# A change to a kernel

A Trainium2 kernel in raw Bass. Each change is traced through the code before it is run; then its result is given, and at the end why.

## The kernel

This version passes the check below. Parts that the changes do not touch are left out, as marked.

~~~python
from contextlib import ExitStack
import numpy as np
import concourse.bass as bass
from concourse import mybir
from concourse.alu_op_type import AluOpType as ALU
ACT = mybir.ActivationFunctionType
AX = mybir.AxisListType
F32 = mybir.dt.float32
BF16 = mybir.dt.bfloat16
I32 = mybir.dt.int32
B = 64
NI, NT = 16, 77
N = NI + NT
TOK = B * N
# ... lines 15 to 25 left out
UB = 4
UT = UB * N
ST = 124
SUB = UT // ST
UNITS = B // UB
S, R, M, H, G = 8, 16, 64, 32, 64
E = S * M
TN = 496
TILES = TOK // TN
TSUB = TN // ST
EB, KH = M // 16, H // 8
PAIRS = S // 2
# ... lines 38 to 41 left out
ZROWS = 6 * R + 3
# ... lines 43 to 67 left out
def wait(eng, sem, value):
    if isinstance(value, int) and value <= 0:
        return
    eng.wait_ge(sem, value)
def dve_gated(tile, duo, piece=1):
    before = sum(d < duo for d in DVE_DUOS)
# ... lines 74 to 76 left out
    before = sum(1 if d in POOL_DUOS else 2 for d in range(duo))
# ... lines 78 to 97 left out
def build(nc, t):
    with ExitStack() as ctx:
        def sem(name):
            return ctx.enter_context(nc.semaphore(name))
        def sb(name, shape, dt=F32):
            return ctx.enter_context(nc.sbuf_tensor(name, shape, dt))
        h0 = nc.dram_tensor("h0_scratch", (TOK, D), F32, kind="Internal").ap()
        h1d = nc.dram_tensor("h1_scratch", (TOK, D), F32, kind="Internal").ap()
# ... lines 106 to 111 stand in the diff
        b2p = sb("b2_pad", [128, PAIRS, 32])
        g1w = sb("g1w", [128, G])
        g1b = sb("g1b", [G, 1])
        g2w = sb("g2w", [G + 1, D])
        arena = sb("arena", [128, ARENA])
        class Carver:
            def __init__(self, start=0, end=ARENA):
                self.at, self.end = start, end
# ... lines 120 to 132 left out
        ring = ctx.enter_context(nc.psum_tensor("ring", [128, RING, 512], F32))
        code_bank = ctx.enter_context(nc.psum_tensor("code", [128, 512], F32))
        pair0, pair1 = ring[:, 0:2], ring[:, 2:4]
# ... lines 136 to 142 left out
        w2f = cr(128, [EB, S, KH * R])
# ... lines 144 to 172 left out
        b2f = c1(128, [PAIRS, R])
# ... lines 174 to 184 left out
        cbd = cl(128, [E])
        c2 = Carver(0, LATE)
        wv = c2(128, [CH, UT])
        wsq = c2(128, [CH, UT])
        wpi = c2(128, [CH, UT])
# ... lines 190 to 200 left out
        xT = {k: c2(DH2, [2, UT]) for k in "AG"}
        w2pi = c2(128, [CH, UT])
# ... lines 203 to 221 left out
        h1 = c2(ST, [SUB, D])
        zf = c2(128, [UT])
        zr = c2(128, [UT])
        zh = c2(128, [3, UT], BF16)
        sc = c2(ST, [SUB, S, M + 8])
        v8 = c2(ST, [SUB, S, 8])
        v4 = c2(ST, [SUB, S, 8])
        mr = c2(ST, [SUB, S, M + 8])
# ... lines 230 to 238 stand in the diff
        c3 = Carver()
        gst = c3(128, [2, PAIRS, TN])
        zst = c3(ZROWS, [2, PAIRS, TN], BF16)
        assert c3.at <= attended_end
        hid = c3(128, [2, 2, TN])
        gated = c3(128, [SPACES, PAIRS, TN])
        comb = c3(128, [TN])
# ... lines 246 to 251 stand in the diff
        s_w1f, s_w2f, s_b2f = sem("w1_raw_loaded"), sem("w2_raw_loaded"), sem("b2_raw_loaded")
        s_const = sem("pool_constants")
        s_cstd = sem("dve_constants")
        s_zero = sem("constants_zeroed")
        s_wc, s_ws = sem("w1_cast_to_part"), sem("w1_rest_taken")
        s_bc = sem("b2_placed")
        s_w2c = sem("w2_placed")
        s_stack = sem("w1_stack_written")
# ... lines 260 to 289 left out
        s_pb = sem("pi_spread")
        s_prs, s_pip = sem("pi_sum_recip"), sem("pi_placed")
        s_wpi, s_rsc = sem("w_pi"), sem("pi_scale_copied")
        s_w2pi = sem("w2_pi")
        s_dt, s_ds, s_dm, s_na = sem("dots_summed"), sem("dots_scaled"), sem("dots_negated"), sem("neg_attn")
        s_o, s_hp, s_h1, s_h1d = sem("attended"), sem("out_product"), sem("h1_ready"), sem("h1_stored")
        s_z, s_zf, s_z1, s_zr, s_z2, s_z3, s_zd = (sem("z_product"), sem("z_copied"), sem("z_part1"), sem("z_rest"),
# ... lines 297 to 304 stand in the diff
        s_ones = sem("one_rows_set")
        s_hp1, s_hid = sem("hidden_product"), sem("hidden_gelu")
        s_gat, s_pg = sem("hidden_gated"), sem("hidden_gated_by_pool")
        s_code, s_comb = sem("chunk_decoded"), sem("code_copied")
        s_f1, s_y1, s_f2, s_out = sem("g1_product"), sem("g1_gelu"), sem("g2_product"), sem("out_added")
        s_h1l, s_od = sem("h1_loaded"), [sem("out_stored0"), sem("out_stored1")]
        def wait_apart(eng, *waits):
            held = [(sm, v if isinstance(v, int) else eng.to_reg(v)) for sm, v in waits]
            if any(not isinstance(v, int) for _, v in held):
                eng.wait_ge(s_const, 1)
            for sm, v in held:
                wait(eng, sm, v)
        def duo_banks(duo):
            low = bank_of((duo, 0))
            assert duo not in WRAPS
            return ring[:, low:low + 2, 0:TN]
        def duo_bank(duo, k):
            return ring[:, bank_of((duo, k)), 0:TN]
        def gt_bank(s):
            return (banks[0], banks[1], pair1[:, 1])[s]
        def chunk(s, hb, k):
            return (s * KH + k) * EB + hb
        h0_b = h0.rearrange("(b n) d -> b n d", b=B)
        h0_u = h0.rearrange("(u s p) d -> u p s d", s=SUB, p=ST)
        h1_u = h1d.rearrange("(u s p) d -> u p s d", s=SUB, p=ST)
# ... lines 330 to 335 stand in the diff
            return ap.rearrange("p (e k m h) -> p e k h m", e=EB, k=KH, m=16)[:, e]
        def stacked(ap, e):
            return ap.rearrange("p (k h e m) -> p e k h m", e=EB, k=KH, m=16)[:, e]
# ... lines 339 to 345 stand in the diff
            eng.wait_ge(s_idma[0], 16 * 4)
            eng.wait_ge(s_idma[1], 16 * 4)
            eng.wait_ge(s_ws, 2)
            eng.wait_ge(s_bc, 1)
            eng.wait_ge(s_w2c, 1)
        def has(u):
            return not isinstance(u, int) or 0 <= u < UNITS
        def stage2_over(eng):
            eng.wait_ge(s_stack, 16 * 9)
            wait(eng, s_h1d, 16 * UNITS)
# ... lines 356 to 361 stand in the diff
            sp.dma_start(widx, t["word_ids"]).then_inc(s_ix, 16)
            sp.dma_start(rowidx, t["row_index"]).then_inc(s_tf, 16)
            early, late = slice(0, EARLY), slice(EARLY, B * NT)
            sp.dma_start(small_ids[:, early], t["small_ids"][:, early]).then_inc(s_tf, 16)
            sp.dma_start(pos_ids[:, early], t["pos_ids"][0:1, early].to_broadcast([128, EARLY])).then_inc(s_tf, 16)
            sp.dma_start(wpos, t["w_pos"]).then_inc(s_tf, 16)
            sp.wait_ge(s_pad, 1)
            sp.dma_start(wsmall[0:SMALL], t["w_small"]).then_inc(s_tf, 16)
            sp.dma_start(tgam, t["gamma"][0:1, :].to_broadcast([TT, D])).then_inc(s_gb, 16)
            sp.dma_start(tbet, t["beta"][0:1, :].to_broadcast([TT, D])).then_inc(s_gb, 16)
            sp.dma_start(small_ids[:, late], t["small_ids"][:, late]).then_inc(s_tl, 16)
            sp.dma_start(pos_ids[:, late],
                         t["pos_ids"][0:1, late].to_broadcast([128, B * NT - EARLY])).then_inc(s_tl, 16)
# ... lines 375 to 377 left out
            for s in range(S):
# ... lines 379 to 388 left out
            sp.dma_start(bout, t["b_out"][0:1, :].to_broadcast([ST, D])).then_inc(s_w2l, 16)
# ... lines 390 to 394 left out
            for s in range(S):
                sp.dma_start(cbd[R * s:R * s + R, M * s:M * s + M], t["ct"][R * s:R * s + R]).then_inc(s_w2l, 16)
            def store_text(jj, par):
                wait_apart(sp, (s_to, jj + 1))
                for bb in range(4):
                    dst = h0_b[16 * bb:16 * bb + 16, bass.ds(NI + 7 * jj, 7), :]
# ... lines 401 to 405 left out
            w2_from = t["w2"].rearrange("(m g a) (s e x) -> a e g m s x", m=16, a=2, s=S, e=EB)
# ... lines 407 to 424 left out
            def store_codes(u):
                wait_apart(sp, (s_z3, u + 1))
                for p in range(3):
                    sp.dma_start(zq[p, :, bass.ds(u * UT, UT)], zh[:, p]).then_inc(s_zd, 16)
            def store_gates(u):
                wait_apart(sp, (s_gc, SUB * (u + 1)))
                sp.dma_start(gq_w[:, :, bass.ds(u * UT, UT)], gh).then_inc(s_gd, 16)
# ... lines 432 to 437 stand in the diff
                if has(i + 1):
                    load_x0(i + 1)
                if has(i - 3):
                    store_gates(i - 3)
                if has(i - 2):
# ... lines 443 to 448 stand in the diff
            for i in range(4):
                pass_sp(i)
            for i in range(4, UNITS - 1):
                pass_sp(i)
            pass_sp(UNITS - 1)
            pass_sp(UNITS)
            def load_codes(tile, half):
                for i in range(6):
                    sp.dma_start(zst[R * i:R * i + R, half],
                                 zq_r[ZP[i], half, :, :, bass.ds(tile * TN, TN)]).then_inc(s_zl[half], 16)
            def load_gates(tile, o):
                for h in range(2):
                    sp.dma_start(gst[64 * h:64 * h + 64, o],
                                 gq_r[o, :, :, bass.ds(tile * TN, TN)]).then_inc(s_gl[o], 16)
            sp.wait_ge(s_h1, UNITS)
            sp.wait_ge(s_zd, 48 * (UNITS - 1))
            sp.wait_ge(s_gd, 16 * (UNITS - 2))
            load_codes(0, 0)
            load_gates(0, 0)
            pass_sp(UNITS + 1)
            load_codes(0, 1)
            load_gates(0, 1)
            pass_sp(UNITS + 2)
            stage2_over(sp)
# ... lines 473 to 478 stand in the diff
            def store_out(tile, par):
                wait_apart(sp, (s_out, TSUB // 2 * (tile + 1)))
                sp.dma_start(out_t[tile], outt[:, par]).then_inc(s_od[par], 16)
            load_h1(0)
            load_bias(0)
            for par in range(2):
                sp.sem_inc(s_od[par], 16)
# ... lines 486 to 508 left out
        def _(pool):
            p_ = nc.gpsimd
            p_.iota(iota_i, pattern=[[0, 1]], base=0, channel_multiplier=1).then_inc(s_const, 1)
            p_.memset(ones_row, 1.0)
            p_.memset(mhalf, -0.5).then_inc(s_const, 1)
            def gather(jj, par):
                wait_apart(pool, (s_emb, jj - 1))
                p_.tensor_copy(wnow[:, par], widx[:, bass.ds(4 * jj, 4)]).then_inc(s_wnow, 1)
                wait_apart(pool, (s_wnow, jj + 1))
                for bb in range(4):
                    p_.indirect_dma_start(
                        word[:, par, bb], None, t["w_word"],
                        bass.IndirectOffsetOnAxis(ap=wnow[:, par, bb:bb + 1], axis=0)).then_inc(s_word[par], 16)
            def text_rstd(jj):
                wait_apart(pool, (s_tmv, jj + 1))
                p_.tensor_scalar_add(tve, tmv[:, :, 1], EPS_TXT).then_inc(s_tve, 1)
                pool.wait_ge(s_tve, jj + 1)
                p_.tensor_tensor(trs, tve, mhalf, ALU.pow).then_inc(s_trs, 1)
# ... lines 527 to 530 left out
            p_.affine_select(out=ident[:], in_=ident[:], compare_op=ALU.not_equal, fill=1.0, base=0,
# ... lines 532 to 534 left out
            p_.affine_select(out=maskh, in_=maskh, compare_op=ALU.is_ge, fill=0.0, base=0,
                             pattern=[[128, CH], [-64, HEADS]], channel_multiplier=1).then_inc(s_c2, 1)
            pool.wait_ge(s_c2, 1)
            p_.affine_select(out=maskh, in_=maskh, compare_op=ALU.is_ge, fill=0.0, base=63,
# ... lines 539 to 541 left out
            for b in range(UB):
# ... lines 543 to 545 left out
                p_.affine_select(out=v, in_=v, compare_op=ALU.not_equal, fill=1.0, base=-32 * b,
# ... lines 547 to 557 left out
            p_.memset(lsel, 0.0)
            p_.memset(pis, 0.0)
            p_.memset(mh2, -0.5).then_inc(s_c2, 1)
            pool.wait_ge(s_c2, 7)
            def rstd(k, u, eps):
                wait_apart(pool, (s_mv[k], u + 1), (s_xn[k], u))
                p_.tensor_scalar_add(ve[k], mv[k][:, :, 1], eps).then_inc(s_ve[k], 1)
                pool.wait_ge(s_ve[k], u + 1)
                p_.tensor_tensor(rs[k], ve[k], mh2, ALU.pow).then_inc(s_rs[k], 1)
            def z_rest(u):
                pool.wait_ge(s_z1, u + 1)
                p_.tensor_tensor(zr, zf, zh[:, 0], ALU.subtract).then_inc(s_zr, 1)
            def z_part3(u):
                pool.wait_ge(s_z2, u + 1)
                p_.tensor_tensor(zh[:, 2], zr, zh[:, 1], ALU.subtract).then_inc(s_z3, 1)
            def shift(u, s):
                pool.wait_ge(s_v8, SUB * u + s + 1)
# ... lines 575 to 586 stand in the diff
            def attended(u, c):
                if c == 0:
                    pool.wait_ge(s_na, u + 1)
                    pool.wait_ge(s_w2pi, CH * (u + 1))
                o = wpi[:, c].rearrange("p (b n) -> p b n", b=UB)
                p_.tensor_tensor(o, o, natt[:, c].unsqueeze(2).to_broadcast([128, UB, N]), ALU.mult).then_inc(s_o, 1)
            def residual_biased(u):
                pool.wait_ge(s_xr, 16 * (u + 1))
                wait(pool, s_h1, u)
                p_.tensor_tensor(xb, xr, bout.unsqueeze(1).to_broadcast([ST, SUB, D]), ALU.add).then_inc(s_xb, 1)
            def pass_pool(i):
# ... lines 598 to 607 left out
                    z_rest(g)
                for c in range(CH):
                    if has(b):
                        attended(b, c)
                    if has(g):
                        if c == 0:
                            shift(g, 0)
                        if c == 3:
# ... lines 616 to 628 stand in the diff
            rstd("A", 0, EPS_LN)
            for i in range(4):
                pass_pool(i)
            for i in range(4, UNITS - 1):
                pass_pool(i)
            for i in range(UNITS - 1, UNITS + 2):
                pass_pool(i)
            stage2_over(pool)
            pool.wait_ge(s_ones, 1)
            p_.memset(y1[G:G + 1], 1.0).then_inc(s_ones, 1)
            def gate_duo(tile, duo):
                quad, block, k, j = parts(duo)
                if duo == first_pool[block // EB]:
                    pool.wait_ge(s_gl[block // EB], 32 * (tile + 1))
                if first_of_quad(duo, POOL_DUOS):
                    wait(pool, s_code, QUADS * tile + quad - SPACES + 1)
                pool.wait_ge(s_hid, banks_gelu(tile, duo))
# ... lines 646 to 653 stand in the diff
                    gate_duo(tile, duo)
                    if duo == BIAS_AFTER and not first:
                        add_bias(tile - 1)
            pool_tile(0, True)
            for tile in range(1, TILES):
                pool_tile(tile, False)
            add_bias(TILES - 1)
        @block.scalar
        def _(act):
            a_ = nc.scalar
            def image(k):
                act.wait_ge(s_ips, k + 1)
                wait(act, s_idma[k % 2], 16 * (k // 2))
                a_.copy(img[:, k % 2], banks[k % 2][:, 0:D]).then_inc(s_iev, 1)
                act.wait_ge(s_iev, k + 1)
                act.dma_start(h0_b[8 * k:8 * k + 8, 0:NI, :], img[:, k % 2]).then_inc(s_idma[k % 2], 16)
            def mean_off(jj):
                act.wait_ge(s_tneg, jj + 1)
                wait(act, s_tmul, jj - 1)
                for bb in range(4):
                    last = a_.activation(tnorm[:, jj % 2, bb], emb[:, jj % 2, D * bb:D * bb + D], ACT.Identity,
                                         bias=tneg[:, bb:bb + 1])
                last.then_inc(s_xm, 1)
            def b2_placed():
                for o in range(2):
                    rows = slice(64 * o, 64 * o + 64)
                    last = a_.copy(b2p[rows, :, 16 * o:16 * o + 16], b2f[rows])
                last.then_inc(s_bc, 1)
            for jj in range(JJ):
# ... lines 683 to 689 left out
                if jj == 7:
                    act.wait_ge(s_w1f, 16 * (S + 1))
                    for e in range(EB):
                        a_.copy(stacked(w1h[:, 0], e), units_first(w1f, e))
                    a_.copy(b1h[:, 0].rearrange("p (h x) -> p h x", h=8),
# ... lines 695 to 698 left out
                if jj == 8:
                    act.wait_ge(s_w2f, 16 * 2 * EB * EB)
                    w2v = w2f.rearrange("p g (j o) (k r) -> p g o j k r", o=2, r=R)
                    w2o = w2p[:].rearrange("p (j o k g) c -> p g o j k c", j=PAIRS, o=2, k=KH)
                    for g in range(EB):
                        for o in range(2):
                            last = a_.copy(w2o[:, g, o, :, :, 16 * o:16 * o + 16], w2v[:, g, o])
                    last.then_inc(s_w2c, 1)
                if jj == 9:
                    act.wait_ge(s_ws, 1)
                    a_.copy(w1h[:, 1], w1r)
                    a_.copy(b1h[:, 1], b1r).then_inc(s_wc, 1)
            stage1_over(act)
            def norm(k, u, src):
                act.wait_ge(s_nb[k], u + 1)
                wait(act, s_tp[k], u)
                for s in range(SUB):
                    last = a_.activation(xn[k][:, s], src[:, s], ACT.Identity, bias=nb[k][:, s:s + 1],
                                         scale=rs[k][:, s:s + 1])
                last.then_inc(s_xn[k], 1)
            def copy_xT(k, u):
                act.wait_ge(s_tp[k], u + 1)
                a_.copy(xT[k], ring[0:DH2, 4:6, 0:UT]).then_inc(s_xt_[k], 1)
            def w_copy(u, c):
                act.wait_ge(s_wp, CH * u + c + 1)
                wait(act, s_w2pi, CH * (u - 1) + c + 1)
                src = pair0[:, c % 2, 0:UT]
                a_.copy(wv[:, c], src).then_inc(s_wv, 1)
                for b in range(UB):
                    last = a_.activation(wsq[:, c, N * b:N * b + N], src[:, N * b:N * b + N], ACT.Square,
                                         accum_out=n2[:, c, b:b + 1])
                last.then_inc(s_wsq, 1)
            def copy_bias(u):
# ... lines 732 to 737 stand in the diff
                wait(act, s_z3, u)
                a_.copy(zf, pair1[:, 1, 0:UT]).then_inc(s_zf, 1)
                a_.copy(zh[:, 0], pair1[:, 1, 0:UT]).then_inc(s_z1, 1)
            def z_part2(u):
                act.wait_ge(s_zr, u + 1)
                a_.copy(zh[:, 1], zr).then_inc(s_z2, 1)
            def scores_copy(u, s):
                act.wait_ge(s_sp, SUB * u + s + 1)
                wait(act, s_mr, SUB * u)
                wait(act, s_sd, SUB * u)
                a_.copy(sc[:, s, :, 0:M], banks[2][0:ST, :].rearrange("p (a b) -> p a b", a=S)).then_inc(s_sc, 1)
            def logits_exp(u):
                act.wait_ge(s_lm, u + 1)
                a_.activation(pe_, lg, ACT.Exp, bias=nmax, accum_out=psm).then_inc(s_pe, 1)
            def pi_placed(u):
                act.wait_ge(s_pi, u + 1)
                wait(act, s_pb, CH * u)
                for b in range(UB):
                    rows = slice(32 * b, 32 * b + 32)
                    last = a_.copy(pis[rows, b, 0:N], pi[rows])
                last.then_inc(s_pip, 1)
            def scores_exp(u, s):
# ... lines 760 to 765 stand in the diff
                    wait(act, s_gd, 16 * u)
                    wait(act, s_bp, u)
                a_.copy(gh[:, :, ST * s:ST * s + ST],
                        gt_bank(s)[:, 0:4 * ST].rearrange("p (a b) -> p a b", a=4)).then_inc(s_gc, 1)
            def stack_w1():
                for i in range(6):
                    act.dma_start(w1s[R * i:R * i + R].rearrange("r (s x) -> r s x", s=S),
                                  w1h[:, WP[i]]).then_inc(s_stack, 16)
                for p in range(3):
                    act.dma_start(w1s[6 * R + p:6 * R + p + 1], b1h[:, p]).then_inc(s_stack, 16)
            def pass_act(i):
# ... lines 777 to 787 left out
                for c in range(CH):
                    if has(a):
                        w_copy(a, c)
                    if has(g):
                        if c < SUB:
                            scores_copy(g, c)
                        if c == 1:
                            z_part2(g)
                            scores_exp(g, 0)
                        if c == 4:
# ... lines 798 to 805 stand in the diff
                    pi_placed(a)
                if has(a + 1):
                    norm("A", a + 1, x0)
                if has(g):
                    gates_copy(g, 1)
                    gates_copy(g, 2)
            norm("A", 0, x0)
            for i in range(4):
                if i == 2:
                    act.wait_ge(s_stack, 16 * 9)
                pass_act(i)
            for i in range(4, UNITS - 1):
                pass_act(i)
# ... lines 819 to 824 stand in the diff
            def gelu(tile, duo):
                if duo in DVE_DUOS:
                    for k in range(2):
                        act.wait_ge(s_hp1, 2 * (DUOS * tile + duo) + k + 1)
                        product = duo_bank(duo, k)
                        a_.activation(product, product, ACT.Gelu_apprx_tanh).then_inc(s_hid, 1)
                    return
# ... lines 832 to 834 left out
                if duo in WRAPS:
                    for k in range(2):
                        product = duo_bank(duo, k)
                        last = a_.activation(to_pool[:, k], product, ACT.Gelu_apprx_tanh)
                    last.then_inc(s_hid, 1)
                else:
                    product = duo_banks(duo)
                    a_.activation(to_pool, product, ACT.Gelu_apprx_tanh).then_inc(s_hid, 1)
            def copy_code(tile):
                act.wait_ge(s_code, QUADS * (tile + 1))
                a_.copy(comb, code_bank[:, 0:TN]).then_inc(s_comb, 1)
            def gelu_out(tile):
                act.wait_ge(s_f1, tile + 1)
                a_.activation(y1[0:G], ring[0:G, bank_of(("f1", 0)), 0:TN], ACT.Gelu_apprx_tanh,
# ... lines 849 to 863 left out
        def _(dve):
# ... lines 865 to 870 left out
            v_.memset(ident[:], 0.0)
# ... lines 872 to 880 left out
            def onehots(jj, par):
                wait(dve, s_tps, jj - 1)
                v_.tensor_scalar(ohp[:, par].rearrange("p a b -> p (a b)"), pos_ids[:, bass.ds(jj * 448, 448)],
                                 iota_f, None, ALU.is_equal)
                v_.tensor_scalar(ohs[0:SMALL, par].rearrange("p a b -> p (a b)"), small_ids[:, bass.ds(jj * 448, 448)],
                                 rowidx, None, ALU.is_equal).then_inc(s_oh, 1)
            def scaled(jj, par):
                dve.wait_ge(s_xm, jj + 1)
                dve.wait_ge(s_trs, jj + 1)
                for bb in range(4):
                    last = v_.scalar_tensor_tensor(out=tmul[:, bb], in0=tnorm[:, par, bb], scalar=trs[:, bb:bb + 1],
                                                   in1=tgam, op0=ALU.mult, op1=ALU.mult)
                last.then_inc(s_tmul, 1)
            def shifted(jj, par):
                dve.wait_ge(s_tmul, jj + 1)
                wait(dve, s_todma[par], use_count(jj, par))
                v_.tensor_tensor(tout[:, par], tmul, tbet.unsqueeze(1).to_broadcast([TT, 4, D]),
                                 ALU.add).then_inc(s_to, 1)
# ... lines 899 to 902 left out
            def text_step(jj, par):
# ... lines 904 to 911 left out
                v_.tensor_tensor(emb[:, par].rearrange("p (a b) -> p a b", a=2),
                                 (pair0, pair1)[par][0:TT, :, 0:2 * D],
                                 word[:, par].rearrange("p (a b) d -> p a (b d)", a=2), ALU.add).then_inc(s_emb, 1)
# ... lines 915 to 927 left out
                v_.tensor_scalar(tneg, tmv[:, :, 0], -1.0, None, ALU.mult).then_inc(s_tneg, 1)
# ... lines 929 to 945 left out
            v_.tensor_tensor(b1r.rearrange("p (h x) -> p h x", h=8), b1f.rearrange("p e (m h) -> p h (e m)", h=8),
                             b1h[:, 0].rearrange("p (h x) -> p h x", h=8), ALU.subtract)
            for e in range(EB):
                last = v_.tensor_tensor(stacked(w1r, e), units_first(w1f, e), stacked(w1h[:, 0], e), ALU.subtract)
# ... lines 950 to 955 left out
            v_.tensor_tensor(b1h[:, 2], b1r, b1h[:, 1], ALU.subtract)
            v_.tensor_tensor(w1h[:, 2], w1r, w1h[:, 1], ALU.subtract).then_inc(s_ws, 1)
# ... lines 958 to 961 left out
            v_.memset(sc[:, :, :, M:M + 8], SENTINEL)
# ... lines 963 to 965 left out
            dve.wait_ge(s_w2l, 16 * (6 + UB + S))
# ... lines 967 to 975 left out
            def mean_term(k, u):
                dve.wait_ge(s_rs[k], u + 1)
                wait(dve, s_xn[k], u)
                v_.scalar_tensor_tensor(out=nb[k], in0=mv[k][:, :, 0], scalar=-1.0, in1=rs[k],
                                        op0=ALU.mult, op1=ALU.mult).then_inc(s_nb[k], 1)
            def top8(u, s):
                n = SUB * u + s
                wait_apart(dve, (s_sc, n + 1), (s_sd, SUB * u))
                for g in range(S):
                    last = v_.max(v8[:, s, g], sc[:, s, g, 0:M])
                last.then_inc(s_v8, 1)
            def top4(u, s):
                dve.wait_ge(s_v8, SUB * u + s + 1)
                v_.tensor_copy(v4[:, s, :, 0:4], v8[:, s, :, 0:4]).then_inc(s_v4, 1)
            def mark(u, s):
                wait_apart(dve, (s_v4, SUB * u + s + 1))
                for g in range(S):
                    last = v_.match_replace(mr[:, s, g], v4[:, s, g], sc[:, s, g], CHOSEN)
                last.then_inc(s_mr, 1)
            def raw(u, s):
# ... lines 996 to 1011 stand in the diff
            def pi_made(u):
                dve.wait_ge(s_pr, u + 1)
                wait(dve, s_pip, u)
                v_.tensor_scalar(pi, pe_, prc, None, ALU.mult).then_inc(s_pi, 1)
            def pi_sum(u):
                dve.wait_ge(s_pi, u + 1)
                v_.tensor_reduce(pss, pi, AX.X, ALU.add).then_inc(s_ps, 1)
            def pi_sum_eps(u):
                dve.wait_ge(s_ps, u + 1)
                v_.tensor_scalar(pse, pss, 1e-8, None, ALU.add).then_inc(s_pse, 1)
            def pi_complete(u):
                dve.wait_ge(s_pse, u + 1)
                v_.reciprocal(prs, pse).then_inc(s_prs, 1)
            def pi_scale_placed(u):
                dve.wait_ge(s_prs, u + 1)
                wait(dve, s_pb, CH * u)
                v_.tensor_scalar(pis[:, :, N], unitsel, prs, None, ALU.mult).then_inc(s_pix, 1)
            def w_pi(u, c):
                dve.wait_ge(s_pb, CH * u + c + 1)
                pb = pair0[:, c % 2, 0:UB * (N + 1)].rearrange("p (b n) -> p b n", b=UB)
                v_.tensor_tensor(wpi[:, c].rearrange("p (b n) -> p b n", b=UB),
                                 wv[:, c].rearrange("p (b n) -> p b n", b=UB), pb[:, :, 0:N],
                                 ALU.mult).then_inc(s_wpi, 1)
                v_.tensor_copy(rsc[:, c], pb[:, :, N]).then_inc(s_rsc, 1)
            def attn_dots(u, c):
                dve.wait_ge(s_w2pi, CH * u + c + 1)
                v_.tensor_reduce(dots[:, c], w2pi[:, c].rearrange("p (b n) -> p b n", b=UB), AX.X,
                                 ALU.add).then_inc(s_dt, 1)
            def neg_attn(u):
                dve.wait_ge(s_dt, CH * (u + 1))
                dve.wait_ge(s_rsc, CH * (u + 1))
                v_.tensor_tensor(dsc, dots, rsc, ALU.mult).then_inc(s_ds, 1)
                dve.wait_ge(s_ds, u + 1)
                v_.tensor_scalar(dmi, dsc, -1.0, -1.0, ALU.mult, ALU.add).then_inc(s_dm, 1)
                dve.wait_ge(s_dm, u + 1)
                v_.reciprocal(natt, dmi).then_inc(s_na, 1)
# ... lines 1048 to 1050 left out
            def norms_inverted(u):
                dve.wait_ge(s_nm, u + 1)
                v_.reciprocal(inv, n2m).then_inc(s_inv, 1)
            def head_weights(u):
                dve.wait_ge(s_inv, u + 1)
                for b in range(UB):
                    last = v_.tensor_tensor(lsel[:, b, :, 0:HEADS], maskh,
                                            inv[:, :, b:b + 1].to_broadcast([128, CH, HEADS]), ALU.mult)
                last.then_inc(s_L, 1)
            def logits_max(u):
                dve.wait_ge(s_lg, u + 1)
                v_.tensor_scalar(lg, pair1[:, 0, 0:N], tempc, None, ALU.mult).then_inc(s_lt, 1)
                dve.wait_ge(s_lt, u + 1)
                v_.tensor_reduce(nmax, lg, AX.X, ALU.max, negate=True).then_inc(s_lm, 1)
            def residual(u, half):
                if half == 0:
# ... lines 1067 to 1070 left out
                    v_.tensor_tensor(h1[:, 0:2], banks[3][0:ST, 0:2 * D].rearrange("p (a b) -> p a b", a=2),
                                     xb[:, 0:2], ALU.add)
                else:
                    v_.tensor_tensor(h1[:, 2], banks[2][0:ST, 0:D], xb[:, 2], ALU.add).then_inc(s_h1, 1)
            def pass_dve(i):
# ... lines 1076 to 1091 left out
                    for c in range(2, CH):
                        attn_dots(b, c)
                    neg_attn(b)
                if has(g):
                    top8(g, 0)
                    top4(g, 0)
                    mark(g, 0)
                    top8(g, 1)
# ... lines 1100 to 1132 stand in the diff
                    pi_recip(a)
                    pi_made(a)
                    pi_sum(a)
                    pi_sum_eps(a)
                    pi_complete(a)
                    pi_scale_placed(a)
                if has(a + 1):
                    mean_term("A", a + 1)
# ... lines 1141 to 1153 left out
            for i in range(4, UNITS - 1):
                pass_dve(i)
            for i in range(UNITS - 1, UNITS + 2):
# ... lines 1157 to 1159 left out
            def gate_duo(tile, duo):
# ... lines 1161 to 1165 left out
                for p in range(2):
                    dve.wait_ge(s_hid, banks_gelu(tile, duo, p))
                    v_.tensor_tensor(gated[:, quad % SPACES, j + p], duo_bank(duo, p),
                                     gst[:, block // EB, j + p], ALU.mult).then_inc(s_gat, 1)
            def add_out(tile, half, par):
# ... lines 1171 to 1177 left out
                v_.tensor_tensor(outt[:, par, 2 * half:2 * half + 2],
                                 ring[0:ST, bank_of((f"f2_{half}", 0)), 0:2 * D].rearrange("p (a b) -> p a b", a=2),
                                 h1t[:, 2 * half:2 * half + 2], ALU.add).then_inc(s_out, 1)
# ... lines 1181 to 1196 left out
        def _(pe):
            t_ = nc.tensor
            def image(k):
                wait(pe, s_iev, k - 1)
                for c in range(KC):
                    t_.matmul(banks[k % 2][:, 0:D], xt[:, c, 128 * k:128 * k + 128], wtok[:, c],
                              start=(c == 0), stop=False)
                t_.matmul(banks[k % 2][:, 0:D], ones_row, tokb, start=False, stop=True).then_inc(s_ips, 1)
            def tables(jj, par):
                pe.wait_ge(s_oh, jj + 1)
                wait(pe, s_emb, jj - 1)
                for bb in range(4):
                    o = (pair0, pair1)[par][0:TT, bb // 2, D * (bb % 2):D * (bb % 2) + D]
                    t_.matmul(o, ohp[:, par, bb], wpos, start=True, stop=False)
                    last = t_.matmul(o, ohs[:, par, bb], wsmall, start=False, stop=True)
# ... lines 1212 to 1228 left out
            pe.wait_ge(s_w2l, 16 * (6 + UB + S))
            def transposes(k, u, other_done):
                pe.wait_ge(s_xn[k], u + 1)
                wait(pe, *other_done)
                for s in range(SUB):
                    for h in range(2):
                        last = t_.transpose(banks[h][0:DH2, ST * s:ST * s + ST], xn[k][:, s, DH2 * h:DH2 * h + DH2],
                                            ident[0:ST, 0:ST])
                last.then_inc(s_tp[k], 1)
            def w_product(u, c):
# ... lines 1239 to 1243 left out
                    wait(pe, s_wsq, CH * u + c - 1)
                o = pair0[:, c % 2, 0:UT]
                for h in range(2):
                    mm = t_.matmul(o, wq[:, h, 128 * c:128 * c + 128], xT["A"][:, h], start=(h == 0), stop=(h == 1))
                mm.then_inc(s_wp, 1)
            def bias(u):
                pe.wait_ge(s_gc, SUB * (u + 1))
                wait(pe, s_lt, u + 3 if has(u + 2) else UNITS)
# ... lines 1252 to 1257 stand in the diff
                for h in range(2):
                    mm = t_.matmul(pair1[:, 1, 0:UT], pz[:, h], xT["G"][:, h], start=(h == 0), stop=(h == 1))
                mm.then_inc(s_z, 1)
            def scores(u, s):
                if s == 0:
                    pe.wait_ge(s_zf, u + 1)
                    pe.wait_ge(s_h1, u + 1)
                wait(pe, s_sc, SUB * u + s)
                t_.matmul(banks[2][0:ST, :], zf[:, ST * s:ST * s + ST], cbd, start=True, stop=True).then_inc(s_sp, 1)
# ... lines 1267 to 1272 stand in the diff
                                         wsq[:, c, N * b:N * b + N], start=(c == 0), stop=(c == CH - 1))
                last.then_inc(s_lg, 1)
            def spread_pi(u, c):
                pe.wait_ge(s_pix, u + 1)
                pe.wait_ge(s_pip, u + 1)
                if c < 2:
                    pe.wait_ge(s_wsq, CH * u + 5 + c)
                else:
                    wait(pe, s_rsc, CH * u + c - 1)
                t_.matmul(pair0[:, c % 2, 0:UB * (N + 1)], headsel[:, c], pis.rearrange("p b n -> p (b n)"),
# ... lines 1283 to 1291 stand in the diff
                if s == 0:
                    pe.wait_ge(s_o, CH * (u + 1))
                    wait(pe, s_h1, u)
                if s == 2:
                    wait(pe, s_sc, SUB * u)
                o = banks[3][0:ST, D * s:D * s + D] if s < 2 else banks[2][0:ST, 0:D]
                for c in range(CH):
                    last = t_.matmul(o, wpi[:, c, ST * s:ST * s + ST], wout[:, c], start=(c == 0), stop=(c == CH - 1))
                if s == 2:
                    last.then_inc(s_hp, 1)
            def pass_pe(i):
# ... lines 1303 to 1316 left out
                    spread_pi(b, 5)
                if has(g):
                    z_product(g)
                for c in range(CH):
                    if has(a):
                        w_product(a, c)
                    if has(g) and c < SUB:
# ... lines 1324 to 1329 stand in the diff
                    gates_transposed(g, 0)
                if has(b):
                    out_product(b, 1)
                if has(a):
                    logits(a)
                if has(g):
                    gates_transposed(g, 1)
                if has(b):
                    out_product(b, 2)
                if has(g):
                    gates_transposed(g, 2)
            for i in range(4):
                pass_pe(i)
            for i in range(4, UNITS):
                pass_pe(i)
# ... lines 1345 to 1351 stand in the diff
            pe.wait_ge(s_w, 64)
            def bank_free(tile, x):
                before, (user, piece) = bank_user_before(tile, x)
                if user == "f1":
                    wait(pe, s_y1, before)
                elif user == "f2_0":
                    wait(pe, s_out, 2 * before - 1)
# ... lines 1359 to 1364 left out
            def hidden(tile, duo):
# ... lines 1366 to 1369 left out
                for p in range(2):
                    bank_free(tile, (duo, p))
                    x = chunk(2 * (j + p) + o, eb, k) * 128
                    t_.matmul(duo_bank(duo, p), w1s[:, x:x + 128], zst[:, o, j + p],
                                   start=True, stop=True).then_inc(s_hp1, 1)
            def decode(tile, quad):
                pe.wait_ge(s_gat, dve_gated(tile, 2 * quad + 1))
                pe.wait_ge(s_pg, pool_gated(tile, 2 * quad + 1))
                if quad == 0:
                    wait(pe, s_comb, tile)
                block, k = divmod(quad, KH)
                o, eb = divmod(block, EB)
                for j in range(PAIRS):
                    mm = t_.matmul(code_bank[32 * j:32 * j + 32, 0:TN], w2p[:, chunk(2 * j + o, eb, k)],
# ... lines 1384 to 1386 left out
            def out1(tile, during):
                if during is not None:
                    bank_free(during, ("f1", 0))
                pe.wait_ge(s_cb, tile + 1)
                pe.wait_ge(s_h1l, 16 * (tile + 1))
                t_.matmul(ring[0:G, bank_of(("f1", 0)), 0:TN], g1w[:], code, start=True, stop=True).then_inc(s_f1, 1)
            def out2(tile, half, during):
# ... lines 1394 to 1397 left out
                for k in range(2):
                    x = ST * (2 * half + k)
                    mm = t_.matmul(ring[0:ST, bank_of(at), D * k:D * k + D], y1[:, x:x + ST], g2w[:],
# ... lines 1401 to 1424 left out
def kernel(**inputs):
# ... lines 1426 to 1466 left out
    for name, v in arrays.items():
        v = np.ascontiguousarray(v)
        feed["in_" + name] = v
        t[name] = nc.dram_tensor("in_" + name, v.shape, mybir.dt.from_np(v.dtype), kind="ExternalInput").ap()
    t["out"] = nc.dram_tensor("out_h", (B, N, D), F32, kind="ExternalOutput").ap()
# ... lines 1472 to 1474 left out
~~~

## The check

Each version is built for the chip and then run in the instruction-level simulator with its race detector on. The run must end, and the outputs must be finite and agree with the reference within bounds. A version can fail by a data race, a semaphore race, a deadlock, NaN or inf, wrong values, a read of memory that it has not written, or a refusal by the build. The simulator fills memory that was never written with NaN and refuses most reads of bytes that still belong to an earlier tile.

## Change 1, to the kernel above

~~~diff
--- before.py
+++ after.py
@@ -106,6 +106,7 @@
         zq = nc.dram_tensor("z_parts", (3, S * R, TOK), BF16, kind="Internal").ap()
         bq = nc.dram_tensor("bias_codes", (S * R, TOK), F32, kind="Internal").ap()
         gq = nc.dram_tensor("gates", (E, TOK), F32, kind="Internal").ap()
+        rq = nc.dram_tensor("gate_scales", (S, TOK), F32, kind="Internal").ap()
         ident = sb("ident", [128, 128])
         w1s = sb("w1_stack", [ZROWS, E * H], BF16)
         w2p = sb("w2_pad", [128, S * 16, 32])
@@ -230,9 +231,11 @@
         sd = c2(ST, [SUB, E])
         se = c2(ST, [SUB, E])
         gu = c2(ST, [SUB, E])
+        vd = c2(ST, [SUB, S, 4])
+        vx = c2(ST, [SUB, S, 4])
         gs = c2(ST, [SUB, S])
         gr = c2(ST, [SUB, S])
-        gg = c2(ST, [SUB, E])
+        rt = c2(SUB * S, [ST])
         ct = Carver(LATE, LATE + 3 * 1024 + 3 * 256)
         gh = ct(128, [4, UT])
         bt = ct(128, [UT])
@@ -246,6 +249,8 @@
         code = c3(128, [TN])
         y1 = c3(G + 1, [TN])
         bias_t = c3(128, [TN])
+        scale_t = c3(128, [TN])
+        biased = c3(128, [TN])
         h1t = c3(ST, [TSUB, D])
         outt = c3(ST, [2, TSUB, D])
         s_w = sem("weights_loaded")
@@ -297,8 +302,10 @@
                                                    sem("z_part2"), sem("z_part3"), sem("z_stored"))
         s_sp, s_sc, s_v8, s_v4, s_mr = (sem("scores"), sem("scores_copied"), sem("top8"), sem("top4"),
                                         sem("chosen_marked"))
-        s_sd, s_se, s_gu, s_gs, s_gr, s_gg = (sem("scores_shifted"), sem("scores_exp"), sem("gates_raw"),
-                                              sem("gates_summed"), sem("gates_recip"), sem("gates_ready"))
+        s_sd, s_se, s_gu, s_gs, s_gr = (sem("scores_shifted"), sem("scores_exp"), sem("gates_raw"),
+                                        sem("top4_summed"), sem("gate_scales_made"))
+        s_vd, s_vx = sem("top4_shifted"), sem("top4_exp")
+        s_rp, s_rt, s_rd = sem("gate_scales_transposed"), sem("gate_scales_copied"), sem("gate_scales_stored")
         s_gt, s_gc, s_gd = sem("gates_transposed"), sem("gates_copied"), sem("gates_stored")
         s_gl = [sem(f"gates_loaded{q}") for q in range(2)]
         s_zl = [sem(f"codes_loaded{q}") for q in range(2)]
@@ -330,6 +337,7 @@
         h1_t = h1d.rearrange("(u s p) d -> u p s d", s=TSUB, p=ST)
         out_t = t["out"].rearrange("b n d -> (b n) d").rearrange("(u s p) d -> u p s d", s=TSUB, p=ST)
         gq_w = gq.rearrange("(q e) t -> e q t", e=128)
+        rq_u = rq.rearrange("e (u s n) -> u s e n", s=SUB, n=ST)
         gq_r = gq.rearrange("(j o m) t -> o m j t", j=PAIRS, o=2)
         zq_r = zq.rearrange("p (j o r) t -> p o r j t", j=PAIRS, o=2)
         def units_first(ap, e):
@@ -339,7 +347,7 @@
         s_wnow = sem("word_indices_placed")
         s_bp, s_bt, s_bd, s_bl = (sem("bias_product"), sem("bias_copied"), sem("bias_stored"),
                                   sem("bias_loaded"))
-        s_cb = sem("bias_added")
+        s_ba, s_cb = sem("bias_added"), sem("code_scaled")
         def stage1_over(eng):
             eng.wait_ge(s_todma[0], 64 * 6)
             eng.wait_ge(s_todma[1], 64 * 5)
@@ -356,6 +364,7 @@
             wait(eng, s_zd, 48 * UNITS)
             wait(eng, s_gd, 16 * UNITS)
             wait(eng, s_bd, 16 * UNITS)
+            wait(eng, s_rd, 16 * UNITS)
         block = ctx.enter_context(nc.Block())
         @block.sync
         def _(sp):
@@ -432,6 +441,9 @@
             def store_bias(u):
                 wait_apart(sp, (s_bt, u + 1))
                 sp.dma_start(bq[:, bass.ds(u * UT, UT)], bt).then_inc(s_bd, 16)
+            def store_scales(u):
+                wait_apart(sp, (s_rt, u + 1))
+                sp.dma_start(rq_u[u], rt).then_inc(s_rd, 16)
             def pass_sp(i):
                 if has(i - 1):
                     load_xr(i - 1)
@@ -443,6 +455,7 @@
                     store_codes(i - 2)
                 if has(i - 3):
                     store_bias(i - 3)
+                    store_scales(i - 3)
                 if has(i - 1):
                     store_h1(i - 1)
             load_x0(0)
@@ -473,6 +486,7 @@
             def load_bias(tile):
                 wait_apart(sp, (s_cb, tile))
                 sp.dma_start(bias_t, bq[:, bass.ds(tile * TN, TN)]).then_inc(s_bl, 16)
+                sp.dma_start(scale_t, rq[:, bass.ds(tile * TN, TN)].unsqueeze(1).to_broadcast([S, R, TN])).then_inc(s_bl, 16)
             def load_h1(tile):
                 wait_apart(sp, (s_out, TSUB // 2 * tile))
                 sp.dma_start(h1t, h1_t[tile]).then_inc(s_h1l, 16)
@@ -575,12 +589,6 @@
                 wait(pool, s_se, SUB * u)
                 p_.tensor_tensor(sd[:, s].rearrange("p (a b) -> p a b", a=S), sc[:, s, :, 0:M],
                                  v8[:, s, :, 0:1].to_broadcast([ST, S, M]), ALU.subtract).then_inc(s_sd, 1)
-            def gates(u, s):
-                pool.wait_ge(s_gr, SUB * u + s + 1)
-                wait(pool, s_gt, SUB * u)
-                p_.tensor_tensor(gg[:, s].rearrange("p (a b) -> p a b", a=S),
-                                 gu[:, s].rearrange("p (a b) -> p a b", a=S),
-                                 gr[:, s].unsqueeze(2).to_broadcast([ST, S, M]), ALU.mult).then_inc(s_gg, 1)
             def w2_pi(u, c):
                 pool.wait_ge(s_wpi, CH * u + c + 1)
                 p_.tensor_tensor(w2pi[:, c], wpi[:, c], wv[:, c], ALU.mult).then_inc(s_w2pi, 1)
@@ -616,13 +624,9 @@
                             shift(g, 1)
                 if has(g):
                     z_part3(g)
-                    gates(g, 0)
                     shift(g, 2)
                 if has(b):
                     residual_biased(b)
-                if has(g):
-                    gates(g, 1)
-                    gates(g, 2)
                 if has(a + 1):
                     rstd("A", a + 1, EPS_LN)
             pool.wait_ge(s_w2l, 16 * (6 + UB + S))
@@ -646,8 +650,10 @@
                 p_.tensor_tensor(gated[:, quad % SPACES, j:j + 2], hid[:, POOL_DUOS.index(duo) % 2],
                                  gst[:, block // EB, j:j + 2], ALU.mult).then_inc(s_pg, 1)
             def add_bias(tile):
-                wait_apart(pool, (s_comb, tile + 1), (s_bl, 16 * (tile + 1)))
-                p_.tensor_tensor(code, comb, bias_t, ALU.add).then_inc(s_cb, 1)
+                wait_apart(pool, (s_comb, tile + 1), (s_bl, 32 * (tile + 1)))
+                p_.tensor_tensor(biased, comb, bias_t, ALU.add).then_inc(s_ba, 1)
+                pool.wait_ge(s_ba, tile + 1)
+                p_.tensor_tensor(code, biased, scale_t, ALU.mult).then_inc(s_cb, 1)
             first_pool = [min(d for d in POOL_DUOS if d >= DUOS // 2 * o) for o in range(2)]
             def pool_tile(tile, first):
                 for duo in POOL_DUOS:
@@ -732,6 +738,10 @@
                 act.wait_ge(s_bp, u + 1)
                 wait(act, s_bd, 16 * u)
                 a_.copy(bt, pair1[:, 0, 0:UT]).then_inc(s_bt, 1)
+            def copy_scales(u):
+                act.wait_ge(s_rp, u + 1)
+                wait(act, s_rd, 16 * u)
+                a_.copy(rt, pair1[0:SUB * S, 0, UT:UT + ST]).then_inc(s_rt, 1)
             def z_copies(u):
                 act.wait_ge(s_z, u + 1)
                 wait(act, s_zd, 48 * u)
@@ -760,6 +770,10 @@
                 act.wait_ge(s_sd, SUB * u + s + 1)
                 wait(act, s_gu, SUB * u)
                 a_.activation(se[:, s], sd[:, s], ACT.Exp).then_inc(s_se, 1)
+            def top4_exp(u):
+                act.wait_ge(s_vd, u + 1)
+                wait(act, s_gs, u)
+                a_.activation(vx, vd, ACT.Exp).then_inc(s_vx, 1)
             def gates_copy(u, s):
                 act.wait_ge(s_gt, SUB * u + s + 1)
                 if s == 0:
@@ -798,8 +812,10 @@
                             scores_exp(g, 1)
                 if has(g - 1):
                     copy_bias(g - 1)
+                    copy_scales(g - 1)
                 if has(g):
                     scores_exp(g, 2)
+                    top4_exp(g)
                     gates_copy(g, 0)
                 if has(a):
                     logits_exp(a)
@@ -819,6 +835,7 @@
             for i in range(UNITS - 1, UNITS + 2):
                 pass_act(i)
             copy_bias(UNITS - 1)
+            copy_scales(UNITS - 1)
             stage2_over(act)
             act.wait_ge(s_ones, 2)
             act.wait_ge(s_w, 64)
@@ -996,16 +1013,22 @@
                 n = SUB * u + s
                 dve.wait_ge(s_se, n + 1)
                 dve.wait_ge(s_mr, n + 1)
-                wait(dve, s_gg, SUB * u)
+                wait(dve, s_gt, SUB * u)
                 v_.scalar_tensor_tensor(out=gu[:, s].rearrange("p (a b) -> p a b", a=S), in0=mr[:, s, :, 0:M],
                                         scalar=CHOSEN, in1=se[:, s].rearrange("p (a b) -> p a b", a=S),
                                         op0=ALU.is_equal, op1=ALU.mult).then_inc(s_gu, 1)
-            def raw_sum(u, s):
-                dve.wait_ge(s_gu, SUB * u + s + 1)
-                v_.tensor_reduce(gs[:, s], gu[:, s].rearrange("p (a b) -> p a b", a=S), AX.X, ALU.add).then_inc(s_gs, 1)
-            def raw_recip(u, s):
-                dve.wait_ge(s_gs, SUB * u + s + 1)
-                v_.reciprocal(gr[:, s], gs[:, s]).then_inc(s_gr, 1)
+            def top4_shifted(u):
+                dve.wait_ge(s_v8, SUB * (u + 1))
+                wait(dve, s_vx, u)
+                v_.tensor_tensor(vd, v8[:, :, :, 0:4], v8[:, :, :, 0:1].to_broadcast([ST, SUB, S, 4]),
+                                 ALU.subtract).then_inc(s_vd, 1)
+            def top4_summed(u):
+                dve.wait_ge(s_vx, u + 1)
+                v_.tensor_reduce(gs, vx, AX.X, ALU.add).then_inc(s_gs, 1)
+            def scales_made(u):
+                dve.wait_ge(s_gs, u + 1)
+                wait(dve, s_rp, u)
+                v_.reciprocal(gr, gs).then_inc(s_gr, 1)
             def pi_recip(u):
                 dve.wait_ge(s_pe, u + 1)
                 v_.reciprocal(prc, psm).then_inc(s_pr, 1)
@@ -1100,33 +1123,25 @@
                     top4(g, 1)
                     raw(g, 0)
                     mark(g, 1)
-                    raw_sum(g, 0)
                     top8(g, 2)
-                    raw_recip(g, 0)
                     top4(g, 2)
                     raw(g, 1)
+                    top4_shifted(g)
                     mark(g, 2)
                 if has(a):
                     norms_floored(a)
-                if has(g):
-                    raw_sum(g, 1)
-                if has(a):
                     norms_inverted(a)
-                if has(g):
-                    raw_recip(g, 1)
-                if has(a):
                     head_weights(a)
                 if has(g):
                     raw(g, 2)
+                    top4_summed(g)
                 if has(a + 1):
                     dve.wait_ge(s_x0, 16 * (a + 2))
                     bn_stats("A", a + 1, x0)
                 if has(g):
-                    raw_sum(g, 2)
+                    scales_made(g)
                 if has(a + 1):
                     bn_aggr("A", a + 1)
-                if has(g):
-                    raw_recip(g, 2)
                 if has(a):
                     logits_max(a)
                 if has(a):
@@ -1252,6 +1267,10 @@
                 for j in range(PAIRS):
                     mm = t_.matmul(pair1[32 * j:32 * j + 32, 0, 0:UT], b2p[:, j], gh[:, j], start=True, stop=True)
                 mm.then_inc(s_bp, 1)
+            def scales_transposed(u):
+                pe.wait_ge(s_gr, u + 1)
+                t_.transpose(pair1[0:SUB * S, 0, UT:UT + ST], gr.rearrange("p a b -> p (a b)"),
+                             ident[0:ST, 0:ST]).then_inc(s_rp, 1)
             def z_product(u):
                 pe.wait_ge(s_xt_["G"], u + 1)
                 wait(pe, s_gc, SUB * u)
@@ -1267,6 +1286,7 @@
             def logits(u):
                 pe.wait_ge(s_L, u + 1)
                 wait(pe, s_bt, u - 2)
+                wait(pe, s_rt, u - 2)
                 for b in range(UB):
                     for c in range(CH):
                         last = t_.matmul(pair1[32 * b:32 * b + 32, 0, 0:N], lsel[:, b, c],
@@ -1283,9 +1303,9 @@
                           start=True, stop=True).then_inc(s_pb, 1)
             def gates_transposed(u, s):
                 pe.wait_ge(s_z1, u + 1)
-                pe.wait_ge(s_gg, SUB * u + s + 1)
+                pe.wait_ge(s_gu, SUB * u + s + 1)
                 for q in range(4):
-                    last = t_.transpose(gt_bank(s)[:, ST * q:ST * q + ST], gg[:, s, 128 * q:128 * q + 128],
+                    last = t_.transpose(gt_bank(s)[:, ST * q:ST * q + ST], gu[:, s, 128 * q:128 * q + 128],
                                         ident[0:ST, 0:ST])
                 last.then_inc(s_gt, 1)
             def out_product(u, s):
@@ -1324,6 +1344,7 @@
                         scores(g, c)
                 if has(g - 1):
                     bias(g - 1)
+                    scales_transposed(g - 1)
                 if has(b):
                     out_product(b, 0)
                 if has(g):
@@ -1345,7 +1366,9 @@
             for i in range(UNITS, UNITS + 2):
                 pass_pe(i)
             bias(UNITS - 1)
+            scales_transposed(UNITS - 1)
             pe.wait_ge(s_bt, UNITS)
+            pe.wait_ge(s_rt, UNITS)
             pe.wait_ge(s_gc, SUB * UNITS)
             pe.wait_ge(s_stack, 16 * 9)
             pe.wait_ge(s_ones, 1)
~~~

### Trace

1. The diff, hunk by hunk.
- DRAM `rq` (8, TOK) F32 is added.
- `c2` gains `vd`, `vx` [124,3,8,4] and `rt` [24,124], and loses `gg`. `c3` gains `scale_t`, `biased` [128,496].
- Semaphores: `s_gg` goes. `s_vd`, `s_vx`, `s_rp`, `s_rt`, `s_rd`, `s_ba` arrive.
- `rq_u` view; `stage2_over` waits `s_rd`.
- SP: `store_scales`, and a second DMA in `load_bias` on `s_bl`.
- Pool: `gates` removed; `add_bias` split into add and multiply.
- ACT: `copy_scales`, `top4_exp`.
- DVE: `raw` waits `s_gt`; `top4_shifted`, `top4_summed`, `scales_made` replace `raw_sum` and `raw_recip`.
- PE: `scales_transposed` into `pair1[0:24, 0, 372:496]`; `logits` waits `s_rt`; `gates_transposed` reads `gu`; tail waits.

2. Constants: UT=372, SUB=3, UNITS=16, TILES=12. From the SP offsets, a=i, b=i−1, g=i−2.

3. Space. `c2` gains 96+96+124 words and loses 1536, so it shrinks. `c3` gains 992 words, 3968 bytes. ARENA and the rest of the `c3` total are in lines left out, so no sum can be formed. `assert c3.at <= attended_end` stands before the growth.

4. Values. Formerly each gate was exp/sum. Now raw exps feed both the decode and `bias`, and both are linear in the gates. Code row 32j+16o+r belongs to subspace s=2j+o, so the row is 16s+r. The broadcast `[S, R, TN]` of `rq` gives partition 16s+r the scale of s. The sum over the top 4 of `v8` equals the sum over the four marked entries. `rt` partition is 8·sub+e, and `rq_u[u]` is ordered "s e n" with token 372u+124s+n. The indices agree.

5. Reuse of `gu`. `raw(u,s)` writes it after `wait(dve, s_gt, SUB * u)`; u=5 needs 15, all transposes of unit 4. The reader waits `s_gu >= SUB*u+s+1`. Both directions hold. The removed `gates` took with it waits on `s_gr` and `s_gt`, guarding only `gg`.

6. `v8`, newly read by `top4_shifted(u)` after `s_v8 >= 3(u+1)`. Is the overwrite by `top8(u+1,0)` ordered after that read? `top4_summed(u)` comes earlier in the DVE program and waits `s_vx >= u+1`. ACT gives that only after `s_vd >= u+1`, the completion of the read. That chain closes it.

7. `vd`, `vx`, `gs`, `gr`. The `vd` rewrite waits `s_vx >= u`, and the `vx` rewrite waits `s_gs >= u`. The `gs` rewrite in unit u+1 has no direct wait on `s_gr`. `scales_made(u)` gives `s_gr`, PE's `scales_transposed(u)` waits on it, and PE later issues `gates_transposed(u+1,2)` in that pass. However, `raw(u+1,2)` waits only `s_gt >= 3(u+1)`, which belongs to the earlier pass, so that route fails. Another exists: `top4_exp(u+1)` follows `copy_scales(u)` on ACT, which waited `s_rp >= u+1`, hence `s_gr >= u+1`. `top4_summed(u+1)` waits `s_vx >= u+2`. Ordered. The `gr` rewrite waits `s_rp >= u`, after the transpose that read it.

8. PSUM bank 2, `pair1[:, 0]`. The Trainium skill, "PSUM — Partial Sum Buffer", states that two engines on one bank and quadrant collide even at disjoint columns. In pass i, with u=i−3, PE runs:
`bias(u)`, whose last matmul does `.then_inc(s_bp, 1)`,
then `scales_transposed(u)`, waiting only `pe.wait_ge(s_gr, u + 1)`, writing partitions 0–23, columns 372–495.
ACT's `copy_bias(u)` waits `s_bp >= u+1` and `s_bd >= 16u`, then reads `pair1[:, 0, 0:UT]` on all 128 partitions, quadrant 0 included.
First trip, i=3, u=0: `s_bp` becomes 1, and ACT's `s_bd` wait is skipped for value 0. `s_gr >= 1` was given in DVE pass 2 or arrives independently. Does anything put the transpose before ACT's read, or after it? The transpose does not wait on `s_bt`. The copy waits on `s_bp`, which fires before the transpose, and `s_rp` is waited on only afterwards in `copy_scales`. The bytes are disjoint (1488 upward against 0–1487), yet bank and quadrant are shared. The same holds at u=7 and in the tail, where `pe.wait_ge(s_bt, UNITS)` comes after `scales_transposed(15)`. A PE write and an ACT read of bank 2, quadrant 0, are unordered on every trip.

9. Other users of bank 2. DVE's `logits_max` read precedes the transpose through `wait(pe, s_lt, u + 3 ...)` in `bias`, which counts unit u+2's read. `logits(a)` waits `s_rt >= a−2`; for a=3 that is 1, the copy of unit 0 made in the same pass. The next DVE read follows `s_lg`, so it is after `copy_scales`. The previous `copy_scales(u−1)` precedes the transpose through `logits(u+2)` while that exists. At u=14 `bias` waits `s_gc >= 45`, which ACT gives after `copy_scales(13)` in program order; its completion is not directly awaited. This is a lesser suspicion, met late.

10. Deadlock. ACT pass i: `copy_scales(g−1)` needs `s_rp`, which needs `s_gr` from DVE pass i−1, already free. `top4_exp(g)` needs `s_vd`; DVE reaches it after `raw(g,1)`, needing `scores_exp(g,1)`, earlier on ACT. `raw(g,2)` needs `scores_exp(g,2)`, after `copy_scales`, with no dependence on DVE pass i beyond `s_lt` of pass i−1. `gates_transposed(g,2)` needs `raw(g,2)`, which precedes `logits_max`. PE's `logits(a)` needs `head_weights(a)`, before `raw(g,2)`. No cycle appears.

11. `rt` and `s_rd`. One store per unit, 16 units, 256 in total, matching `16 * UNITS`. `copy_scales(u)` waits `16u`, and `store_scales(u)` is issued only after `s_rt >= u+1`, so one DMA is in flight. `rq` is read after `stage2_over(sp)`.

12. `s_bl`. Two DMAs per tile, wait 32(tile+1): 32 for tile 0, 384 for tile 11. The next pair waits `s_cb >= tile`, given after the multiply, so only full counts satisfy the wait. `biased` is ordered by `s_ba`; its next write follows `s_bl`, which follows `s_cb`.

13. Legality. The transpose is fp32, 124×24, inside one bank (496 ≤ 512), starting at partition 0. The load pairs a [128,496] destination with an [8,16,496] broadcast source; the Trainium skill, "DMA: Bandwidth & Descriptors", allows a repeating source. Whether the builder accepts the differing shapes, here and for `rq_u[u]`, the Trainium skill does not say.

14. Weighing. Values, counts and SBUF reuse close, and no cycle was found. Space in `c3` and the DMA shapes remain unprovable from the printed lines. The one fault that follows from printed lines is step 8: the transpose into bank 2 is unordered against `copy_bias` from pass 3 onward. It is missing ordering on every schedule, though flagging it depends on the two accesses being judged by bank, as their bytes differ. The forecast is a PSUM bank conflict reported as a data race.

Verdict before the run: it fails with a data race (chance of passing: 30 in 100).

### Result

The version failed with a data race.

~~~text
PsumBankConflict: PSUM bank conflict (core 0): Activation READ(ring) and the earlier PE WRITE(ring) both use PSUM bank 2, partitions 0-31, and nothing orders them: the earlier instruction is PE instruction #381 and engine Activation is only synchronized with PE instructions through #380.
Prior Instruction I-13554 :  PE Matmult wait:S[gate_scales_made]>=1 out=[dt.float32@ring_set+1396:[[3584, 24], [1, 124]]] in=[dt.float32@ident_set:[[128, 124], [1, 124]], dt.float32@arena_set+25528:[[38840, 124], [1, 24]]] start_tensor_calc=True stop_tensor_calc=True is_transpose=True tile_size=(128, 32) tile_position=(0, 0)  update:S[gate_scales_transposed]++1
Current Instruction I-3077 : ACT TensorCopy wait:S[bias_product]>=1 out=[dt.float32@arena_set+29688:[[38840, 128], [1, 372]]] in=[dt.float32@ring_set+1024:[[3584, 128], [1, 372]]]  update:S[bias_copied]++1
~~~

## Trying a fix

Step 8 found this fault. PE #381, I-13554, is the first `scales_transposed`; I-3077 is `copy_bias`, whose `bias_product` wait reaches only #380. The copy must follow both writes. Waiting on `s_rp` there needs nothing that the following `copy_scales` does not already await.

~~~diff
--- before.py
+++ after.py
@@ -737,4 +737,5 @@
             def copy_bias(u):
                 act.wait_ge(s_bp, u + 1)
+                act.wait_ge(s_rp, u + 1)
                 wait(act, s_bd, 16 * u)
                 a_.copy(bt, pair1[:, 0, 0:UT]).then_inc(s_bt, 1)
~~~

With `s_rp >= u + 1` awaited, the bias matmuls and the transpose both precede both ACT reads of bank 2, in the tail too. No count changes and no cycle should appear, since `s_rp` does not depend on `copy_bias(u)`. The next `bias` is ordered behind `copy_scales` through later `s_gc` increments. The remaining risk is a fault hidden behind the first, in the new top-4 chain, the scale loads or stage 2; passing looks likelier than not. Chance of passing: 77 in 100.

The patched version passed the check.

The run confirms that the added `s_rp` wait closes the reported conflict and that nothing behind it fails the check; the patched version was not run on a chip. It cures the fault by fixing one of the two safe orders: the transpose now always comes before `copy_bias`. "The copy must follow both writes" is too strong: the transpose could instead have waited for `s_bt`.

## Why change 1 failed

The deciding rule comes from the Trainium skill, "PSUM — Partial Sum Buffer", and the message agrees: PSUM is guarded by bank and quadrant, not by address. Before the change, `logits` was held behind the bias copy by `wait(pe, s_bt, u - 2)`; the transpose slipped in ahead of that wait. On a chip an overlap would raise `PSUM_COLLISION` (status 1004) and could give the reader wrong data, by that page (not run).

The trace in hindsight. Step 8 decided it, with the right pair, bank, quadrant and first unit. Step 5 is false in "guarding only `gg`": the `s_gr` wait guarded the reads of `gr` and `gu`. Step 7 is false in "waits only `s_gt >= 3(u+1)`": `raw` also waits `s_se` and `s_mr`, and `scores_exp(u+1,2)` follows `copy_scales(u)` on ACT. Step 10 is false in "no dependence on DVE pass i": `scores_exp(g,2)` waits `s_sd` from Pool's `shift(g,2)`, which waits `s_v8` from `top8(g,2)` of the same pass; that call stands before `raw(g,2)`, so it makes no cycle. Step 2's a, b, g were inferred, their definitions being left out, and step 3 rested on left-out sizes. The message settles step 14's doubt: the check judges by bank. The patched version settles, for the build and simulator only, the `c3` space and the DMA shapes of step 13. It keeps step 9's lesser suspicion at u=14 unchanged, and that was not flagged.

To carry over. When a change puts a new PE write into spare columns of a PSUM bank, list every ACT or DVE access to that bank and quadrant, and check that each is ordered after the new write's completion or that the write is ordered after its completion, by a direct wait or by a chain of waits through other engines. A semaphore given by the PE instruction before the new write does not cover it.
